# A change to a kernel

A Trainium2 kernel in raw Bass. Each change is traced through the code before it is run; then its result is given, and at the end why.

## The inputs

From the reference program:

~~~python
kernel_name = 'mk_flamingo_gated_d4_seqx_r4_60af94'
~~~

The reference program's inputs, by name, type and shape:

~~~text
x: float32 [8, 256, 256]
ctx_1024: float32 [8, 256, 256]
mask_Bx1xSxS2_bf0: bool [8, 1, 256, 256]
mask_Bx1xS2_ik1: int32 [8, 1, 256]
g_xattn: float32 [4]
g_ffn: float32 [4]
L0_xattn_Wq: float32 [256, 256]
L0_xattn_bq: float32 [256]
L0_xattn_Wk: float32 [256, 256]
L0_xattn_bk: float32 [256]
L0_xattn_Wv: float32 [256, 256]
L0_xattn_bv: float32 [256]
L0_xattn_Wo: float32 [256, 256]
L0_xattn_bo: float32 [256]
L0_ffn_Wg: float32 [256, 8]
L0_ffn_W1: float32 [8, 256, 1024]
L0_ffn_b1: float32 [8, 1024]
L0_ffn_W2: float32 [8, 1024, 256]
L0_ffn_b2: float32 [8, 256]
L0_ffn_Ws1: float32 [256, 1024]
L0_ffn_bs1: float32 [1024]
L0_ffn_Ws2: float32 [1024, 256]
L0_ffn_bs2: float32 [256]
L1_xattn_Wv: float32 [16, 16]
L1_xattn_Wk: float32 [16, 16]
L1_xattn_Wq: float32 [16, 16]
L1_xattn_Wo: float32 [256, 256]
L1_xattn_bo: float32 [256]
L1_ffn_W1: float32 [4, 256, 1024]
L1_ffn_b1: float32 [4, 1024]
L1_ffn_W2: float32 [4, 1024, 256]
L1_ffn_b2: float32 [4, 256]
L1_ffn_Wg: float32 [256, 4]
L1_ffn_bg: float32 [4]
L2_xattn_wq_w: float32 [256, 256]
L2_xattn_wq_b: float32 [256]
L2_xattn_wk_w: float32 [256, 256]
L2_xattn_wk_b: float32 [256]
L2_xattn_wv_w: float32 [256, 256]
L2_xattn_wv_b: float32 [256]
L2_xattn_wo_w: float32 [256, 256]
L2_xattn_wo_b: float32 [256]
L2_xattn_ln_g: float32 [256]
L2_xattn_ln_b: float32 [256]
L2_ffn_q_node_w: float32 [15, 256]
L2_ffn_q_node_b: float32 [15]
L2_ffn_q_w1: float32 [16, 256, 64]
L2_ffn_q_b1: float32 [16, 64]
L2_ffn_q_w2: float32 [16, 64, 256]
L2_ffn_q_b2: float32 [16, 256]
L2_ffn_k_node_w: float32 [15, 256]
L2_ffn_k_node_b: float32 [15]
L2_ffn_k_w1: float32 [16, 256, 64]
L2_ffn_k_b1: float32 [16, 64]
L2_ffn_k_w2: float32 [16, 64, 256]
L2_ffn_k_b2: float32 [16, 256]
L2_ffn_v_node_w: float32 [15, 256]
L2_ffn_v_node_b: float32 [15]
L2_ffn_v_w1: float32 [16, 256, 64]
L2_ffn_v_b1: float32 [16, 64]
L2_ffn_v_w2: float32 [16, 64, 256]
L2_ffn_v_b2: float32 [16, 256]
L3_xattn_Wq: float32 [256, 256]
L3_xattn_bq: float32 [256]
L3_xattn_Wk: float32 [256, 256]
L3_xattn_bk: float32 [256]
L3_xattn_Wv: float32 [256, 256]
L3_xattn_bv: float32 [256]
L3_xattn_Wo: float32 [256, 256]
L3_xattn_bo: float32 [256]
L3_xattn_g0: float32 [256]
L3_xattn_beta0: float32 [256]
L3_ffn_router_w: float32 [8, 256]
L3_ffn_router_b: float32 [8]
L3_ffn_w1: float32 [8, 256, 1024]
L3_ffn_b1: float32 [8, 1024]
L3_ffn_w2: float32 [8, 1024, 256]
L3_ffn_b2: float32 [8, 256]
L3_ffn_gamma: float32 [256]
L3_ffn_beta: float32 [256]
~~~

## The kernel

This version passes the check below. Parts that the changes do not touch are left out, as marked.

~~~python
from contextlib import ExitStack
import concourse.bass as bass
from concourse import mybir
P = 128
NBATCH, SEQ, D = 8, 256, 256
T = NBATCH * SEQ
NT = T // P
BLK = 512
NB = T // BLK
KD = D // P
H, HD = 16, 16
GH = P // HD
# ... lines 13 to 22 left out
AXX = mybir.AxisListType.X
# ... lines 24 to 54 left out
def wait(eng, sem, value):
    if not isinstance(value, int) or value > 0:
        eng.wait_ge(sem, value)
def decoder_kernel(nc, a, out):
    ctx = ExitStack()
    with ctx:
# ... lines 61 to 69 left out
        def psem(name):
            phase_sems.append(nc.alloc_semaphore(name=name))
            return phase_sems[-1]
# ... lines 73 to 77 left out
        xnT = sb("xnT", [P, KD, T])
# ... lines 79 to 86 left out
        qT = sb("qT", [P, KD, BLK])
        kT = sb("kT", [P, KD, BLK])
        prob = sb("prob", [P, 2, 2, 2, SEQ])
        probT = sb("probT", [P, 4, 2, SEQ])
# ... lines 91 to 95 left out
        negmax = sb("negmax", [P, 2, 2, 2])
        rowsum = sb("rowsum", [P, 2, 2, 2])
        rinv = sb("rinv", [P, 2, 2, 2])
# ... lines 99 to 109 left out
        ident = sb("ident", [P, P])
# ... lines 111 to 130 left out
        ps = ctx.enter_context(nc.psum_tensor("ps", [P, 8, 512], F32))
# ... lines 132 to 230 left out
        def transpose_pair(pe, bank, src):
            for k in range(KD):
                for t in range(2):
                    ins = pe.transpose(ps[:, bank, k * SEQ + t * P:k * SEQ + (t + 1) * P], src[:, t, k * P:(k + 1) * P], ident[:, :])
            return ins
        def store_T(act, dst, bank, blk, u):
            return act.activation(dst[:, :, ds(blk * BLK + u * SEQ, SEQ)],
                                  ps[:, bank, :].rearrange("p (k t) -> p k t", k=KD), ACT.Identity)
        def phase_setup():
# ... lines 240 to 243 left out
            turned = psem("setup_turned")
            kept = [psem(f"setup_kept{j}") for j in range(4)]
            nrm = Norm("setup_norm", 1, 4)
            xs4 = hbuf[:, 3072:4096].rearrange("p (t d) -> p t d", t=4)
# ... lines 248 to 323 left out
        def phase_heads(l, sync_tail):
            causal_l = l == 0
            slot = l % 2
            scale = HD ** -0.5 if l == 0 else D ** -0.5
# ... lines 328 to 339 left out
            maxed = psem(n + "maxed")
# ... lines 341 to 399 left out
            with nc.Block() as block:
# ... lines 401 to 404 left out
                def _(pool):
# ... lines 406 to 426 left out
                    def below_diagonal(b, k):
                        g, kt, p = st_tile(k)
# ... lines 429 to 460 left out
                def _(act):
                    def keep_keys(b, m):
# ... lines 463 to 466 left out
                        bias = col("L0_bk", m) if l == 0 else 0.0
                        act.activation(kT[:, m, :], ps[:, a_bank(f"K{m}", b), :], ACT.Identity, bias=bias).then_inc(a_free, 1)
                    def keep_queries(b, m):
                        blk = b // 2
                        act.wait_ge(a_full, a_no[f"Q{m}", b] + 1)
                        bias = col("L0_bq", m) if l == 0 else 0.0
# ... lines 473 to 503 left out
                    def exponentials(b, k):
                        g, kt, p = st_tile(k)
                        act.wait_ge(a_full, a_no["ST", b, k] + 1)
                        if b and k % 8 == 0:
                            act.wait_ge(a_full, a_no[f"AV{g}", b - 1] + 1)
                        q0 = first_q(kt)
                        act.activation(PT[:, k, :, q0:], ps[:, a_bank("ST", b, k), :].rearrange("p (h s) -> p h s", h=2)[:, :, q0:],
                                       ACT.Exp, scale=scale).then_inc(a_free, 1)
# ... lines 512 to 617 left out
                def _(pe):
# ... lines 619 to 648 left out
                    def attend(b, g):
                        bank = a_ready(f"AV{g}", b)
                        if causal_l:
                            pe.wait_ge(cut, 16 * b + 8 * g + 8)
                        else:
                            pe.wait_ge(a_free, a_no["ST", b, 8 * g + 7] + 1)
                        pe.wait_ge(a_free, a_no["V", b] + 1)
                        for half in range(2):
                            for kt in range(2):
                                q0 = first_q(kt)
                                for j in range(4):
                                    ins = pe.matmul(ps[2 * HD * j:2 * HD * (j + 1), bank, half * SEQ + q0:(half + 1) * SEQ],
                                                    va[b % 2][:, kt, g * GH + half * 4 + j, :],
                                                    PT[:, st_no(g, kt, 2 * half + j // 2), j % 2, q0:],
                                                    start=(kt == 0), stop=(kt == 1))
                        ins.then_inc(a_full, 1)
# ... lines 665 to 686 left out
                    def scores(b, j):
                        blk, u = b // 2, b % 2
                        if u == 0 and j == 0:
                            pe.wait_ge(km_in, 4 * blk + 4)
                            pe.wait_ge(a_free, a_no["Q1", b] + 1)
                        for k in (2 * j, 2 * j + 1):
                            qt, g, p = s_tile(k)
                            kk = keys(qt)
                            r = slice(p * 2 * HD, (p + 1) * 2 * HD)
                            bank = ps[:, d_ready("S", b, k), :].rearrange("p (h s) -> p h s", h=2)
                            ins = pe.matmul(bank[:, :, 0:kk], qTb[blk % 2][r, g, u * SEQ + qt * P:u * SEQ + (qt + 1) * P],
                                            kmb[blk % 2][r, :, g, u * SEQ:u * SEQ + kk], start=True, stop=not causal_l)
                            if not causal_l:
                                ins.then_inc(d_full, 1)
# ... lines 701 to 706 left out
                    def scores_T(b, j):
# ... lines 708 to 713 left out
                        for e in range(2):
                            for part in range(2):
                                for k in two:
                                    g, kt, p = st_tile(k)
# ... lines 718 to 773 left out
        def phase_experts(l, func, gi, keep, prefetch):
# ... lines 775 to 785 left out
            s_full = psem(n + "s_full")
# ... lines 787 to 796 left out
            n_full = psem(n + "n_full")
            xT_in = psem(n + "xT_in")
# ... lines 799 to 807 left out
            got = [psem(n + f"got{v}") for v in range(2)]
# ... lines 809 to 811 left out
            t_full = psem(n + "t_full")
            t_in = psem(n + "t_in")
# ... lines 814 to 828 left out
            early = nc.alloc_sbuf_tensor_at(f"{n}hidden", [P, NF, BLK], F32, offset=places["prob"])
# ... lines 830 to 853 left out
            with nc.Block() as block:
# ... lines 855 to 1099 left out
                def _(act):
# ... lines 1101 to 1118 left out
                    def rows_in(s):
                        act.wait_ge(g_full, s + 1)
                        act.activation(xgT, ps[:, 6, 0:KD * FINE].rearrange("p (k t) -> p k t", k=KD), ACT.Identity).then_inc(g_in, 1)
# ... lines 1122 to 1128 left out
                    def norm_T(blk):
                        for u in range(2):
                            act.wait_ge(n_full, blk * 2 + u + 1)
                            store_T(act, xnT, 7 - u, blk, u).then_inc(xT_in, 1)
# ... lines 1133 to 1151 left out
                def _(pe):
# ... lines 1153 to 1157 left out
                    for j in range(NT // 2):
                        wait(pe, r_in, max(0, j - 3))
# ... lines 1160 to 1176 left out
                    def shared_block(blk, u, hT):
# ... lines 1178 to 1184 left out
                        for tp in range(2):
                            wait(pe, s_in, blk * 2)
# ... lines 1187 to 1192 left out
                            ins.then_inc(s_full, 1)
                    def key_value(e):
                        for i in range(2):
                            if e >= 2:
                                pe.wait_ge(t_in, 2 * (e - 2) + i + 1)
# ... lines 1198 to 1201 left out
                            ins.then_inc(t_full, 1)
# ... lines 1203 to 1219 left out
                    def ring_step(s, v, k, last):
# ... lines 1221 to 1232 left out
                        wait(pe, y_out[v], k)
# ... lines 1234 to 1240 left out
                    def norm_T(blk):
                        for u in range(2):
                            if u == 0:
                                pe.wait_ge(nrm.link, nrm.done(blk, 0))
                            wait(pe, xT_in, max(0, blk * 2 + u - 1))
# ... lines 1246 to 1249 left out
                            ins.then_inc(n_full, 1)
# ... lines 1251 to 1262 left out
                    if not shared:
                        product(NB - 1)
                        pe.wait_ge(t_in, 4 * NB)
# ... lines 1266 to 1275 left out
        def phase_resident(l, func, gi, keep, prefetch):
# ... lines 1277 to 1294 left out
            n_full = psem(n + "n_full")
            xT_in = psem(n + "xT_in")
# ... lines 1297 to 1304 left out
            got = [psem(n + f"got{v}") for v in range(2)]
            added = psem(n + "added")
            nrm = Norm(n + "norm", 1, 4)
            t_full = psem(n + "t_full")
            t_in = psem(n + "t_in")
# ... lines 1310 to 1347 left out
            with nc.Block() as block:
                @block.vector
                def _(dve):
# ... lines 1351 to 1438 left out
                    def key_value_bias(blk):
                        dve.wait_ge(t_in, blk * 4 + 4)
# ... lines 1441 to 1447 left out
                    def combine(blk):
                        v = blk % 2
                        dve.wait_ge(got[v], 16 * n_ch * (blk // 2 + 1))
# ... lines 1451 to 1468 left out
                def _(sp):
# ... lines 1470 to 1482 left out
                    def load_result(blk):
                        v = blk % 2
                        wait(sp, added, n_ch * max(0, blk - 1))
                        for c in range(n_ch):
                            rows = a["yg"][c * T + blk * BLK:c * T + (blk + 1) * BLK]
                            sp.dma_start(gat[v][:, c * 4:(c + 1) * 4, :], rows.rearrange("(t p) d -> p t d", p=P)).then_inc(got[v], 16)
# ... lines 1489 to 1536 left out
                def _(act):
                    for j in range(NT // 2):
                        act.wait_ge(r_full, j + 1)
                        act.activation(x_rows[:, 2 * j:2 * j + 2, :], ps[:, j % 4, :].rearrange("p (t d) -> p t d", t=2),
                                       ACT.Identity).then_inc(r_in, 1)
                    def key_value(e):
                        for i, x in enumerate((keys[:, 2 * e:2 * e + 2, :], values[e // 4][:, e % 4 * 2:e % 4 * 2 + 2, :])):
                            act.wait_ge(t_full, 2 * e + i + 1)
                            act.activation(x, ps[:, (2 * e + i) % 4, :].rearrange("p (t d) -> p t d", t=2), ACT.Identity).then_inc(t_in, 1)
                    def product(blk):
                        act.wait_ge(kv_full, blk + 1)
                        act.activation(kv_all[:, blk, :], ps[:, 4 + blk % 2, :], ACT.Identity).then_inc(kv_in, 1)
                    def rows_in(s):
                        act.wait_ge(g_full, s + 1)
                        act.activation(xgT, ps[:, 6, 0:KD * FINE].rearrange("p (k t) -> p k t", k=KD), ACT.Identity).then_inc(g_in, 1)
                    def ring_step(s, v, k, last):
                        act.wait_ge(ld_b[v], k * 32 + 32)
                        for f in range(NF):
                            act.wait_ge(h_full, s * NF + (f + 1))
                            act.activation(hs[:, f, :], hidden(f), func, bias=b1_sb[:, v, f:f + 1]).then_inc(h_in, 1)
                        if not last:
                            rows_in(s + 1)
                    def norm_T(blk):
                        for u in range(2):
                            act.wait_ge(n_full, blk * 2 + u + 1)
                            store_T(act, xnT, 7 - u, blk, u).then_inc(xT_in, 1)
# ... lines 1563 to 1573 left out
                def _(pe):
# ... lines 1575 to 1579 left out
                    for j in range(NT // 2):
                        wait(pe, r_in, max(0, j - 3))
# ... lines 1582 to 1598 left out
                    def key_value(e):
                        for i in range(2):
                            if e >= 2:
                                pe.wait_ge(t_in, 2 * (e - 2) + i + 1)
# ... lines 1603 to 1606 left out
                            ins.then_inc(t_full, 1)
# ... lines 1608 to 1624 left out
                    def ring_step(s, v, k, last):
# ... lines 1626 to 1637 left out
                        wait(pe, y_out[v], k)
# ... lines 1639 to 1645 left out
                    def norm_T(blk):
                        for u in range(2):
                            if u == 0:
                                pe.wait_ge(nrm.link, nrm.done(blk, 0))
                            wait(pe, xT_in, max(0, blk * 2 + u - 1))
# ... lines 1651 to 1654 left out
                            ins.then_inc(n_full, 1)
# ... lines 1656 to 1664 left out
                    pe.wait_ge(t_in, 4 * NB)
# ... lines 1666 to 1671 left out
        def phase_linear(sync_tail):
# ... lines 1673 to 1680 left out
            o_full = psem(n + "o_full")
            o_in = psem(n + "o_in")
            n_full = psem(n + "n_full")
            xT_in = psem(n + "xT_in")
# ... lines 1685 to 1688 left out
            ts4, xs4 = (hbuf[:, i * 1024:(i + 1) * 1024].rearrange("p (t d) -> p t d", t=4) for i in range(2))
            xb = wbuf[:, 0].rearrange("p (t d) -> p t d", t=NT)
            with nc.Block() as block:
# ... lines 1692 to 1719 left out
                def _(act):
                    def norm_T(blk):
                        for u in range(2):
                            act.wait_ge(n_full, blk * 2 + (u + 1))
                            store_T(act, xnT, 7 - u, blk, u).then_inc(xT_in, 1)
                    def body(blk, first):
                        for m in range(KD):
                            act.wait_ge(q_full, blk * 2 + (m + 1))
                            act.activation(qT[:, m, :], ps[:, m, :], ACT.Identity, bias=col("L2_bq", m)).then_inc(q_in, 1)
                        for u in range(2):
                            act.wait_ge(c_full, blk * 2 + (u + 1))
                            act.activation(kT[:, :, u * SEQ:(u + 1) * SEQ], ps[:, 4 + u, :].rearrange("p (m q) -> p m q", m=KD),
                                           ACT.Identity).then_inc(c_in, 1)
# ... lines 1733 to 1736 left out
                def _(dve):
# ... lines 1738 to 1740 left out
                    dve.tensor_reduce(anym[:, 0, :], mask8, AXX, ALU.max).then_inc(poison, 1)
# ... lines 1742 to 1747 left out
                    with dve.Fori(0, NB) as blk:
                        dve.wait_ge(pre, blk * 2 + 2)
                        for u in range(2):
                            dve.wait_ge(o_full, blk * 2 + (u + 1))
# ... lines 1752 to 1755 left out
                            ins.then_inc(o_in, 1)
                        dve.wait_ge(o_in, blk * 2 + 2)
# ... lines 1758 to 1763 left out
                        wait(dve, xT_in, blk * 2)
                        nrm.result(dve, blk, 0, lambda t: xs4[:, t, :], xp)
                @block.tensor
                def _(pe):
                    def norm_T(blk):
                        pe.wait_ge(nrm.link, nrm.done(blk, 0))
                        for u in range(2):
                            transpose_pair(pe, 7 - u, xs4[:, 2 * u:2 * u + 2, :]).then_inc(n_full, 1)
                    def body(blk, first):
                        for m in range(KD):
                            for k in range(KD):
                                ins = pe.matmul(ps[:, m, :], wq[:, k, m * P:(m + 1) * P], xnT[:, k, ds(blk * BLK, BLK)],
# ... lines 1776 to 1779 left out
                        for u in range(2):
                            for m in range(KD):
                                ins = pe.matmul(ps[:, 4 + u, m * SEQ:(m + 1) * SEQ], kv[:, u, m * P:(m + 1) * P],
                                                qT[:, m, u * SEQ:(u + 1) * SEQ], start=True, stop=True)
                            ins.then_inc(c_full, 1)
                        wait(pe, o_in, blk * 2)
                        for u in range(2):
                            pe.wait_ge(c_in, blk * 2 + (u + 1))
                            for t in range(2):
                                for m in range(KD):
                                    ins = pe.matmul(ps[:, 2 + u, t * D:(t + 1) * D], kT[:, m, u * SEQ + t * P:u * SEQ + (t + 1) * P],
                                                    wo[:, m, :], start=(m == 0), stop=(m == 1))
                            ins.then_inc(o_full, 1)
# ... lines 1793 to 1796 left out
        class Single:
            def __init__(self, n):
                self.s_full = psem(n + "s_full")
                self.maxed = psem(n + "maxed")
                self.e_in = psem(n + "e_in")
                self.p_full = psem(n + "p_full")
                self.p_in = psem(n + "p_in")
            def scores(self, pe, blk):
                for u in range(2):
                    for qt in range(2):
                        for k in range(KD):
                            ins = pe.matmul(ps[:, 2 * u + qt, 0:SEQ], qT[:, k, u * SEQ + qt * P:u * SEQ + (qt + 1) * P],
                                            kT[:, k, u * SEQ:(u + 1) * SEQ], start=(k == 0), stop=(k == KD - 1))
                        ins.then_inc(self.s_full, 1)
            def turn(self, pe, blk):
                for u in range(2):
                    pe.wait_ge(self.e_in, blk * 4 + (2 * u + 2))
                    for kt in range(2):
                        for qt in range(2):
                            ins = pe.transpose(ps[:, 6 + u, kt * SEQ + qt * P:kt * SEQ + (qt + 1) * P],
                                               prob[:, u, qt, 0, kt * P:(kt + 1) * P], ident[:, :])
                    ins.then_inc(self.p_full, 1)
            def exps(self, act, blk, from_psum):
                for u in range(2):
                    for qt in range(2):
                        act.wait_ge(self.maxed, blk * 4 + (2 * u + qt + 1))
                        dst = prob[:, u, qt, 0, :]
                        src = ps[:, 2 * u + qt, 0:SEQ] if from_psum else prob[:, u, qt, 1, :]
                        act.activation(dst, src, ACT.Exp, bias=negmax[:, u, qt, 0:1], accum_out=rowsum[:, u, qt, 0:1]).then_inc(self.e_in, 1)
            def turned(self, act, blk):
                for u in range(2):
                    act.wait_ge(self.p_full, blk * 2 + (u + 1))
                    act.activation(probT[:, u].rearrange("p a b -> p (a b)"), ps[:, 6 + u, :], ACT.Identity).then_inc(self.p_in, 1)
        vtok = rowsF[:, 4:8, :]
        def phase_trees(sync_tail):
# ... lines 1832 to 1855 left out
            got = [psem(n + f"got{r}") for r in range(2)]
            got_v = [psem(n + f"got_v{blk}") for blk in range(NB)]
            t_full = psem(n + "t_full")
            t_in = psem(n + "t_in")
            o_full = psem(n + "o_full")
            o_in = psem(n + "o_in")
            rg = psem(n + "rg")
            n_full = psem(n + "n_full")
# ... lines 1864 to 1870 stand in the diff
            decs, chA, chB = (hb(i * LT * NLEAF, LT * NLEAF).rearrange("p (t l) -> p t l", l=NLEAF) for i in range(3))
            o = 3 * LT * NLEAF
            chosen, s1, s2, tmp = (hb(o + i * LT * NPAIR, LT * NPAIR) for i in range(4))
            o += 4 * LT * NPAIR
            pq, pn, pa, pb = (hb(o + i * PT, PT) for i in range(4))
            flags = hb(o + 4 * PT, 2 * LT).rearrange("p (t f) -> p t f", f=2)
            upper, ones = oT[:, 0, 0:P], oT[:, 0, P:2 * P]
            stepno = dec[:, :, :, :].rearrange("p a b c -> p (a b c)")[:, 0:TSTEPS]
# ... lines 1879 to 1887 left out
            prob_flat = prob[:, :, :, :, :].rearrange("p a b c s -> p (a b c s)")
            probT_flat = probT[:, :, :, :].rearrange("p a b s -> p (a b s)")
            att_flat = attw[:, 0].rearrange("p w k n -> p (w k n)")
            q_flat, k_flat = (x[:, :, :].rearrange("p k t -> p (k t)") for x in (qT, kT))
# ... lines 1892 to 1904 left out
            def out_tile(r, t):
                if r == 1:
                    b, j = t // 4, t % 4
                    return xnT[:, j // 2, b * BLK + (j % 2) * D:b * BLK + (j % 2 + 1) * D]
                return (hbuf if r == 0 else vbuf)[:, t * D:(t + 1) * D]
            def turn_outputs(pe, bank, r, t0):
                for k in range(KD):
                    for t in range(2):
                        ins = pe.transpose(ps[:, bank, k * SEQ + t * P:k * SEQ + (t + 1) * P], out_tile(r, t0 + t)[:, k * P:(k + 1) * P], ident[:, :])
                return ins
# ... lines 1915 to 1935 left out
            with nc.Block() as block:
                @block.vector
                def _(dve):
# ... lines 1939 to 1969 left out
                    step(dve.tensor_reduce(flags[:, :, 0], first, AXX, ALU.add))
                    step(dve.tensor_reduce(flags[:, :, 1], second, AXX, ALU.add))
# ... lines 1972 to 1993 left out
                    step(dve.tensor_reduce(pn, below, AXX, ALU.add))
# ... lines 1995 to 2003 left out
                    step(dve.tensor_reduce(flags[:, :, 0], by_tree(tmp, NPAIR), AXX, ALU.add))
# ... lines 2005 to 2011 left out
                    step(dve.tensor_reduce(pair_of, wide.rearrange("p (s e) -> p s e", e=NPAIR), AXX, ALU.add))
# ... lines 2013 to 2016 left out
                    def rows_in(s):
                        if not isinstance(s.s, int) or s.s <= 2:
                            dve.wait_ge(ld_w2[s.r], 16)
                        e = s.expert(dve)
                        wait(dve, y_full, s.g - 2)
                        dve.tensor_copy(w1s[s.v3], w1r[s.r][:, ds(e, 1), :][:, 0, :])
                        dve.wait_ge(g_full, s.g + 1)
                        dve.tensor_copy(xT[s.v3], ps[:, s.v3, 0:D])
                        dve.tensor_scalar(flagT[s.v3][0:NPART], ps[0:NPART, s.v3, D:D + SUB], own[:, s.r:s.r + 1], None, ALU.mult).then_inc(x_in, 1)
                    def ring_step(at_step):
                        s = at_step(2)
                        if s.r < TREES:
                            rows_in(s)
# ... lines 2030 to 2042 stand in the diff
                            dve.wait_ge(rg, blk * 4 + (2 * u + 2))
                            dve.wait_ge(o_full, blk * 2 + (u + 1))
# ... lines 2045 to 2052 stand in the diff
                        wait(dve, n_full, blk * 2)
                        nrm.result(dve, blk, 0, lambda t: xs4[:, t, :], xp)
                @block.sync
                def _(sp):
                    sp.dma_start(lead[:, 0:P + TREES], a["leafm"]).then_inc(ld_leafm, 16)
                    sp.dma_start(b2x, a["L2_b2r"]).then_inc(ld_b2, 16)
                    def load_tree(r):
                        sp.dma_start(wbuf[:, r % 2, :], a["L2_rec"][r, :, 0:REC]).then_inc(ld_w2[r], 16)
# ... lines 2061 to 2066 left out
                    for i, src in enumerate((b2_mid, b2_low)):
                        sp.dma_start(b2T[(i + 1) * NFLAG:(i + 2) * NFLAG], src).then_inc(placed, 16)
                    sp.wait_ge(placed, 32)
                    def load_rows_of(s):
                        wait(sp, g_full, s.g - (ROUND - 1))
# ... lines 2072 to 2089 left out
                def _(pool):
# ... lines 2091 to 2106 left out
                    for r in range(TREES):
                        for v in range(ROUND):
                            pool.wait_ge(y_st[v], len(range(v, TSTEPS * (r + 1), ROUND)) * 16)
                        for t in range(NT):
                            pool.indirect_dma_start(out_tile(r, t), None, a[f"yt{r}"],
                                                    bass.IndirectOffsetOnAxis(rowt[:, t * TREES + r:t * TREES + r + 1], 0)).then_inc(got[r] if r < 2 else got_v[t // 4], 16)
# ... lines 2113 to 2115 left out
                def _(act):
                    act.wait_ge(blank, 1)
                    act.wait_ge(ld_b2, 16)
                    act.activation(b2T[0:NFLAG], b2x, ACT.Identity).then_inc(part, 1)
                    act.wait_ge(part, 2)
                    act.activation(b2_mid, b2x, ACT.Identity).then_inc(part, 1)
                    act.wait_ge(part, 4)
                    act.activation(b2_low, b2x, ACT.Identity).then_inc(part, 1)
                    for j in range(NT // 2):
                        act.wait_ge(r_full, j + 1)
                        for t in range(2):
                            ins = act.activation(x_row(2 * j + t)[:, 0:D], ps[:, j % 4, t * D:(t + 1) * D], ACT.Identity)
                        ins.then_inc(r_in, 1)
                    act.wait_ge(ld_leafm, 16)
                    act.activation(leafm[0:NPART], leafm_ld, ACT.Identity).then_inc(leafm_in, 1)
                    act.wait_ge(ld_b1, 16)
                    act.wait_ge(link, T_STEPS)
                    def hidden(s):
                        e = s.expert(act)
                        wait(act, y_full, s.g - 2)
                        act.wait_ge(h_full, s.g + 1)
                        act.activation(hid[s.v3], ps[:, 3 + s.v3, 0:SUB], ACT.Relu, bias=b1c[:, s.r, ds(e, 1)]).then_inc(h_in, 1)
                    def outputs(s):
                        act.wait_ge(y_full, s.g + 1)
                        if not isinstance(s.k, int) or s.k:
                            act.wait_ge(y_st[s.v], s.k * 16)
                        act.activation(y_sb[s.v], ps[:, 3 + s.v3, SUB:SUB + D], ACT.Identity).then_inc(y_out, 1)
                    def ring_step(at_step):
                        s = at_step(1)
                        if s.r < TREES:
                            hidden(s)
                        outputs(at_step(0))
# ... lines 2148 to 2166 stand in the diff
                @block.tensor
                def _(pe):
                    go = E0 - 1 + E1
                    for t in range(NT):
                        q = t % (NT // 2) * TREES * NODES
                        for k in range(KD):
                            ins = pe.matmul(ps[:, 4 + t // (NT // 2), q:q + TREES * NODES], xnT[:, k, t * P:(t + 1) * P],
                                            gatew[:, k, go:go + TREES * NODES], start=(k == 0), stop=(k == KD - 1))
                    ins.then_inc(nodes, 1)
                    for j in range(NT // 2):
                        wait(pe, r_in, max(0, j - 3))
                        for t in range(2):
                            for k in range(KD):
                                o = t * D + k * P
                                ins = pe.transpose(ps[:, j % 4, o:o + P], xnT[:, k, (2 * j + t) * P:(2 * j + t + 1) * P], ident[:, :])
# ... lines 2182 to 2186 left out
                    def rows_T(s):
                        pe.wait_ge(ld_g[s.v], s.k * 16 + 16)
                        for k in range(KD):
                            pe.transpose(ps[:, s.v3, k * P:(k + 1) * P], rows[s.v][:, k * P:(k + 1) * P], ident[:, :])
                        pe.transpose(ps[0:NPART, s.v3, D:D + SUB], rows[s.v][:, D:ROW], ident[:, :]).then_inc(g_full, 1)
                    def first_product(s):
                        pe.wait_ge(x_in, s.g + 1)
                        wait(pe, y_out, s.g - 2)
# ... lines 2195 to 2203 left out
                        pe.matmul(y, flagT[s.v3], b2T.rearrange("p (e d) -> p e d", e=NPAIR)[:, ds(e, 1), :][:, 0, :], start=False, stop=True).then_inc(y_full, 1)
                    def ring_step(at_step):
                        coming, near = at_step(2), at_step(1)
                        if coming.r < TREES:
                            rows_T(coming)
                        if near.r < TREES:
                            first_product(near)
                        second_product(at_step(0))
                    def norm_T(blk):
# ... lines 2213 to 2219 stand in the diff
                        pe.wait_ge(ld_w2[r], 16)
                    pe.wait_ge(link, T_STEPS)
                    rows_T(Step(0, 0, 0, 0))
                    rows_T(Step(0, 0, 1, 0))
# ... lines 2224 to 2248 stand in the diff
        def phase_padded(sync_tail):
            n = "L3a_"
            wq, wk, wv, wo = (attw[:, 1, i] for i in range(4))
            wvT, wvo = attw[:, 0, 0], attw[:, 0, 1]
            bv_cols = attw[:, 0, 2, :, 0:P]
            padm, pada = wbuf[:, 2, 0:T], wbuf[:, 2, T:2 * T]
            padi = hbuf[:, 0:T].bitcast(I32)
# ... lines 2256 to 2261 left out
            s_full = psem(n + "s_full")
            mskd = psem(n + "masked")
            maxed = psem(n + "maxed")
            e_in = psem(n + "e_in")
            p_full = psem(n + "p_full")
            p_in = psem(n + "p_in")
            o_full = psem(n + "o_full")
            o_in = psem(n + "o_in")
# ... lines 2270 to 2274 left out
            n_full = psem(n + "n_full")
            xT_in = psem(n + "xT_in")
# ... lines 2277 to 2284 left out
            with nc.Block() as block:
# ... lines 2286 to 2299 left out
                def _(act):
                    def queries(blk):
                        for m in range(KD):
                            act.wait_ge(q_full, blk * 4 + (m + 1))
                            act.activation(qT[:, m, :], ps[:, m, :], ACT.Identity, bias=qbias[:, 2 + m:3 + m], scale=D ** -0.5).then_inc(q_in, 1)
                    def keys(blk):
                        for m in range(KD):
                            act.wait_ge(q_full, blk * 4 + (2 + m + 1))
                            act.activation(kT[:, m, :], ps[:, 2 + m, :], ACT.Identity, bias=col("L3_bk", m)).then_inc(q_in, 1)
                    def values(blk, u):
                        act.wait_ge(v_full, blk * 2 + (u + 1))
                        act.activation(v_tok[blk % 2][:, 2 * u:2 * u + 2, :], ps[:, 6 + u, :].rearrange("p (t d) -> p t d", t=2), ACT.Identity).then_inc(v_in, 1)
                    def exponentials(blk, u):
                        act.wait_ge(maxed, blk * 2 + (u + 1))
                        for qt in range(2):
                            ins = act.activation(prob[:, u, qt, 0, :], prob[:, u, qt, 1, :], ACT.Exp, bias=negmax[:, u, qt, 0:1],
                                                 accum_out=rowsum[:, u, qt, 0:1])
                        ins.then_inc(e_in, 1)
                    def turned(blk):
                        for u in range(2):
                            act.wait_ge(p_full, blk * 2 + (u + 1))
                            act.activation(probT[:, u].rearrange("p a b -> p (a b)"), ps[:, u, :], ACT.Identity).then_inc(p_in, 1)
                    def norm_T(blk):
                        for u in range(2):
                            act.wait_ge(n_full, blk * 2 + (u + 1))
                            store_T(act, xnT, 6 + u, blk, u).then_inc(xT_in, 1)
                    def high(j):
# ... lines 2327 to 2329 left out
                        act.activation(wbuf_r[1][:, q], wbuf[:, LAST_LOAD[0], q], ACT.Identity).then_inc(w_hi, 1)
                    act.wait_ge(w_full, 1)
                    act.activation(wvT, ps[:, 6, :].rearrange("p (k d) -> p k d", k=KD), ACT.Identity).then_inc(w_in, 1)
                    act.wait_ge(b_full, 1)
                    act.activation(bv_cols, ps[:, 7, 0:KD * P].rearrange("p (k d) -> p k d", k=KD), ACT.Identity).then_inc(b_in, 1)
                    queries(0)
                    act.wait_ge(w_full, 2)
                    act.activation(wvo, ps[:, 6, :].rearrange("p (k d) -> p k d", k=KD), ACT.Identity).then_inc(w_in, 1)
# ... lines 2338 to 2340 left out
                    for blk in range(NB):
# ... lines 2342 to 2344 left out
                        exponentials(blk, 0)
                        if more:
                            keys(blk + 1)
                        exponentials(blk, 1)
                        if more:
                            values(blk + 1, 0)
                        turned(blk)
# ... lines 2352 to 2358 left out
                def _(dve):
# ... lines 2360 to 2367 left out
                    def mask(blk):
                        for u in range(2):
                            sc = prob[:, u, :, 1, :]
                            pm, pa = (x[:, blk * BLK + u * SEQ:blk * BLK + (u + 1) * SEQ].unsqueeze(1).broadcast_to([P, 2, SEQ]) for x in (padm, pada))
                            done = (blk * 2 + u) * 2
                            dve.wait_ge(s_full, blk * 2 + (u + 1))
# ... lines 2374 to 2377 left out
                            dve.tensor_reduce(negmax[:, u, :, 0], sc, AXX, ALU.max, negate=True).then_inc(maxed, 1)
                    def outputs(blk):
                        for u in range(2):
                            dve.wait_ge(e_in, blk * 2 + (u + 1))
                            dve.reciprocal(rinv[:, u, :, 0], rowsum[:, u, :, 0]).then_inc(inv, 1)
                            dve.wait_ge(inv, blk * 2 + (u + 1))
                            dve.wait_ge(o_full, blk * 2 + (u + 1))
                            for t in range(2):
                                ins = dve.scalar_tensor_tensor(ts4[:, 2 * u + t, :], ps[:, 2 + u, t * D:(t + 1) * D], rinv[:, u, t, 0:1],
                                                               rowsA[:, 1, :], ALU.mult, ALU.add)
                            ins.then_inc(o_in, 1)
                        dve.wait_ge(o_in, blk * 2 + 2)
# ... lines 2390 to 2408 left out
                def _(pe):
                    def project(blk):
                        for j in range(4):
                            m = j % 2
                            w, src = (wq, xnT) if j < 2 else (wk, ctxT)
                            if j >= 2 and blk >= 2:
                                pe.wait_ge(o_in, (blk - 2) * 2 + (j - 2 + 1))
# ... lines 2416 to 2419 left out
                    def values(blk, u):
                        if blk:
                            pe.wait_ge(v_in, (blk - 1) * 2 + (u + 1))
                        if blk >= 3:
                            pe.wait_ge(xT_in, (blk - 3) * 2 + (u + 1))
# ... lines 2425 to 2430 left out
                    def scores(blk):
                        pe.wait_ge(q_in, blk * 4 + 4)
                        for u in range(2):
                            for qt in range(2):
                                for k in range(KD):
                                    ins = pe.matmul(ps[:, 4 + u, qt * SEQ:(qt + 1) * SEQ], qT[:, k, u * SEQ + qt * P:u * SEQ + (qt + 1) * P],
                                                    kT[:, k, u * SEQ:(u + 1) * SEQ], start=(k == 0), stop=(k == KD - 1))
                            ins.then_inc(s_full, 1)
                    def turn(blk):
                        if blk + 1 < NB:
                            pe.wait_ge(q_in, (blk + 1) * 4 + 2)
                        for u in range(2):
                            pe.wait_ge(e_in, blk * 2 + (u + 1))
                            for kt in range(2):
                                for qt in range(2):
                                    ins = pe.transpose(ps[:, u, kt * SEQ + qt * P:kt * SEQ + (qt + 1) * P],
                                                       prob[:, u, qt, 0, kt * P:(kt + 1) * P], ident[:, :])
                            ins.then_inc(p_full, 1)
                    def attend(blk):
                        if blk + 1 < NB:
                            pe.wait_ge(q_in, (blk + 1) * 4 + 4)
                        elif blk:
                            pe.wait_ge(o_in, blk * 2)
                        pe.wait_ge(v_in, blk * 2 + 2)
                        for u in range(2):
                            pe.wait_ge(p_in, blk * 2 + (u + 1))
                            for t in range(2):
                                for kt in range(2):
                                    ins = pe.matmul(ps[:, 2 + u, t * D:(t + 1) * D], probT[:, u, kt, t * P:(t + 1) * P],
                                                    v_tok[blk % 2][:, 2 * u + kt, :], start=(kt == 0), stop=(kt == 1))
                            ins.then_inc(o_full, 1)
                    def norm_T(blk):
                        pe.wait_ge(nrm.link, nrm.done(blk, 0))
                        pe.wait_ge(v_in, min(blk + 3, NB) * 2)
                        if blk:
                            pe.wait_ge(xT_in, blk * 2)
                        for u in range(2):
# ... lines 2468 to 2471 left out
                            ins.then_inc(n_full, 1)
# ... lines 2473 to 2508 left out
        def phase_last():
# ... lines 2510 to 2523 left out
            with nc.Block() as block:
# ... lines 2525 to 2549 left out
                def _(act):
                    def high(blk):
                        b = ds(blk * BLK, BLK)
                        act.activation(ctxT_r[:, :, b], xnT[:, :, b], ACT.Identity).then_inc(x_hi, 1)
                    def body(blk, last):
                        for f in range(NF):
                            act.wait_ge(h_full, blk * NF + (f + 1))
                            act.activation(hT[:, f, :], ps[:, f % 4, :], ACT.Relu, bias=col("L3_b1", f)).then_inc(h_in, 1)
                            act.wait_ge(h_in, blk * NF + (f + 1))
                            act.activation(hh[:, f, :], hT[:, f, :], ACT.Identity).then_inc(hid_hi, 1)
# ... lines 2560 to 2566 left out
                def _(dve):
# ... lines 2568 to 2570 left out
                    def low(blk):
                        b = ds(blk * BLK, BLK)
                        dve.wait_ge(x_hi, blk + 1)
                        dve.tensor_tensor(xnT_r[:, :, b], xnT[:, :, b], ctxT_r[:, :, b], ALU.subtract).then_inc(x_lo, 1)
# ... lines 2575 to 2596 left out
                def _(pe):
                    with pe.Fori(0, NB) as blk:
# ... lines 2599 to 2608 left out
                        for u in range(2):
                            wait(pe, y_in, blk * 2)
# ... lines 2611 to 2727 left out
~~~

## The check

Each version is built for the chip and then run in the instruction-level simulator with its race detector on. The run must end, and the outputs must be finite and agree with the reference within bounds. A version can fail by a data race, a semaphore race, a deadlock, NaN or inf, wrong values, a read of memory that it has not written, or a refusal by the build. The simulator fills memory that was never written with NaN and refuses most reads of bytes that still belong to an earlier tile. The race detector takes semaphore waits and drains, with what follows from them, as order. Queue order serves between TensorE's matmuls and transposes, except in the row-tile case below; on another engine it does not order a compute instruction's write after an earlier compute instruction's read, whatever the distance. It also counts as data races, when nothing orders them, two engines on one PSUM bank and 32-partition quadrant, reads included; two matmuls from different row tiles of one tiling mode into one bank and quadrant; and two Pool instructions in which different Q7 cores both read or both write the same 16 partitions, the cores being counted from each operand's start partition. A wait on an engine's compute instruction covers its earlier compute instructions. Most reads of SBUF or PSUM bytes last written under another tensor's name are refused, padding included.

## Change 1, to the kernel above

~~~diff
--- before.py
+++ after.py
@@ -1864,7 +1864,8 @@
             xT_in = psem(n + "xT_in")
             nrm = Norm(n + "norm", 1, 4)
             xs4 = wbuf[:, 0, 0:1024].rearrange("p (t d) -> p t d", t=4)
-            at = Single(n)
+            s_full, maxed, e_in = (psem(n + x) for x in ("s_full", "maxed", "e_in"))
+            p_full, p_in = psem(n + "p_full"), psem(n + "p_in")
             LT, PT = TREES * NT, NPAIR * TREES
             def hb(o, w):
                 return hbuf[:, o:o + w]
@@ -2030,13 +2031,15 @@
                     rows_in(Step(0, 0, 0, 0))
                     rows_in(Step(0, 0, 1, 0))
                     ring(dve, ring_step)
+                    def maxima(blk):
+                        for u in range(2):
+                            dve.wait_ge(s_full, blk * 2 + (u + 1))
+                            wait(dve, e_in, blk * 2 - 1 + u)
+                            dve.tensor_reduce(negmax[:, u, :, 0], ps[:, 2 + u, :].rearrange("p (q k) -> p q k", q=2), AXX, ALU.max, negate=True).then_inc(maxed, 1)
+                    maxima(0)
                     for blk in range(NB):
                         for u in range(2):
-                            for qt in range(2):
-                                dve.wait_ge(at.s_full, blk * 4 + (2 * u + qt + 1))
-                                dve.tensor_reduce(negmax[:, u, qt, 0:1], ps[:, 2 * u + qt, 0:SEQ], AXX, ALU.max, negate=True).then_inc(at.maxed, 1)
-                        for u in range(2):
-                            dve.wait_ge(at.e_in, blk * 4 + (2 * u + 2))
+                            dve.wait_ge(e_in, blk * 2 + (u + 1))
                             dve.reciprocal(rinv[:, u, :, 0], rowsum[:, u, :, 0]).then_inc(rg, 1)
                             dve.wait_ge(rg, blk * 4 + (2 * u + 1))
                             dve.tensor_scalar(rinv[:, u, :, 1], rinv[:, u, :, 0], gate(4 + 2), None, ALU.mult).then_inc(rg, 1)
@@ -2045,8 +2048,10 @@
                             xp = x_pair(blk, u)
                             for t in range(2):
                                 x = xp(t)[:, 0, :]
-                                ins = dve.scalar_tensor_tensor(x, ps[:, 4 + u, t * D:(t + 1) * D], rinv[:, u, t, 1:2], x, ALU.mult, ALU.add)
+                                ins = dve.scalar_tensor_tensor(x, ps[:, 6 + u, t * D:(t + 1) * D], rinv[:, u, t, 1:2], x, ALU.mult, ALU.add)
                             ins.then_inc(o_in, 1)
+                        if blk + 1 < NB:
+                            maxima(blk + 1)
                         dve.wait_ge(o_in, blk * 2 + 2)
                         xp = x_tile(blk)
                         nrm.statistics(dve, blk, 0, xp)
@@ -2148,19 +2153,34 @@
                     def norm_T(blk):
                         for u in range(2):
                             act.wait_ge(n_full, blk * 2 + (u + 1))
-                            store_T(act, xnT, 6 + u, blk, u).then_inc(xT_in, 1)
+                            store_T(act, xnT, 4 + u, blk, u).then_inc(xT_in, 1)
                     hidden(Step(0, 0, 0, 0))
                     ring(act, ring_step)
                     for v in range(ROUND):
                         act.wait_ge(y_st[v], len(range(v, TOTAL, ROUND)) * 16)
+                    def rows_in(blk, i):
+                        for u in range(2):
+                            act.wait_ge(t_full, blk * 4 + (2 * i + u + 1))
+                            act.activation((qT, kT)[i][:, :, u * SEQ:(u + 1) * SEQ], ps[:, u, :].rearrange("p (k t) -> p k t", k=KD),
+                                           ACT.Identity, scale=(1.0 if i else D ** -0.5)).then_inc(t_in, 1)
+                    def exponentials(blk, u):
+                        act.wait_ge(maxed, blk * 2 + (u + 1))
+                        for qt in range(2):
+                            ins = act.activation(prob[:, u, qt, 0, :], ps[:, 2 + u, qt * SEQ:(qt + 1) * SEQ], ACT.Exp, bias=negmax[:, u, qt, 0:1],
+                                                 accum_out=rowsum[:, u, qt, 0:1])
+                        ins.then_inc(e_in, 1)
+                    def turned(blk):
+                        for u in range(2):
+                            act.wait_ge(p_full, blk * 2 + (u + 1))
+                            act.activation(probT[:, u].rearrange("p a b -> p (a b)"), ps[:, 4 + u, :], ACT.Identity).then_inc(p_in, 1)
+                    for i in range(2):
+                        rows_in(0, i)
                     for blk in range(NB):
-                        for i, dst in enumerate((qT, kT)):
-                            for u in range(2):
-                                act.wait_ge(t_full, blk * 4 + (2 * i + u + 1))
-                                act.activation(dst[:, :, u * SEQ:(u + 1) * SEQ], ps[:, 2 * i + u, :].rearrange("p (k t) -> p k t", k=KD),
-                                               ACT.Identity, scale=(1.0 if i else D ** -0.5)).then_inc(t_in, 1)
-                        at.exps(act, blk, True)
-                        at.turned(act, blk)
+                        for u in range(2):
+                            exponentials(blk, u)
+                            if blk + 1 < NB:
+                                rows_in(blk + 1, u)
+                        turned(blk)
                         if blk:
                             norm_T(blk - 1)
                     norm_T(NB - 1)
@@ -2213,7 +2233,39 @@
                         pe.wait_ge(nrm.link, nrm.done(blk, 0))
                         wait(pe, xT_in, blk * 2)
                         for u in range(2):
-                            transpose_pair(pe, 6 + u, xs4[:, 2 * u:2 * u + 2, :]).then_inc(n_full, 1)
+                            transpose_pair(pe, 4 + u, xs4[:, 2 * u:2 * u + 2, :]).then_inc(n_full, 1)
+                    def turn_rows(blk):
+                        for i in range(2):
+                            for u in range(2):
+                                wait(pe, t_in, blk * 4 + 2 * i + u - 1)
+                                turn_outputs(pe, u, i, blk * 4 + 2 * u).then_inc(t_full, 1)
+                    def scores(blk):
+                        pe.wait_ge(t_in, blk * 4 + 4)
+                        wait(pe, e_in, blk * 2)
+                        for u in range(2):
+                            for qt in range(2):
+                                for k in range(KD):
+                                    ins = pe.matmul(ps[:, 2 + u, qt * SEQ:(qt + 1) * SEQ], qT[:, k, u * SEQ + qt * P:u * SEQ + (qt + 1) * P],
+                                                    kT[:, k, u * SEQ:(u + 1) * SEQ], start=(k == 0), stop=(k == KD - 1))
+                            ins.then_inc(s_full, 1)
+                    def turn(blk):
+                        wait(pe, xT_in, max(0, blk - 1) * 2)
+                        for u in range(2):
+                            pe.wait_ge(e_in, blk * 2 + (u + 1))
+                            for kt in range(2):
+                                for qt in range(2):
+                                    ins = pe.transpose(ps[:, 4 + u, kt * SEQ + qt * P:kt * SEQ + (qt + 1) * P],
+                                                       prob[:, u, qt, 0, kt * P:(kt + 1) * P], ident[:, :])
+                            ins.then_inc(p_full, 1)
+                    def attend(blk):
+                        wait(pe, o_in, blk * 2)
+                        for u in range(2):
+                            pe.wait_ge(p_in, blk * 2 + (u + 1))
+                            for t in range(2):
+                                for kt in range(2):
+                                    ins = pe.matmul(ps[:, 6 + u, t * D:(t + 1) * D], probT[:, u, kt, t * P:(t + 1) * P],
+                                                    out_tile(2, blk * 4 + 2 * u + kt), start=(kt == 0), stop=(kt == 1))
+                            ins.then_inc(o_full, 1)
                     pe.wait_ge(leafm_in, 1)
                     pe.wait_ge(placed, 32)
                     for r in range(2):
@@ -2224,25 +2276,18 @@
                     first_product(Step(0, 0, 0, 0))
                     ring(pe, ring_step)
                     pe.wait_ge(y_out, TOTAL)
+                    for i in range(2):
+                        pe.wait_ge(got[i], NT * 16)
+                    turn_rows(0)
+                    scores(0)
                     for blk in range(NB):
-                        wait(pe, at.e_in, blk * 4)
-                        for i in range(2):
-                            pe.wait_ge(got[i], NT * 16)
-                            for u in range(2):
-                                turn_outputs(pe, 2 * i + u, i, blk * 4 + 2 * u).then_inc(t_full, 1)
-                        pe.wait_ge(t_in, blk * 4 + 4)
-                        at.scores(pe, blk)
-                        wait(pe, xT_in, max(0, blk - 1) * 2)
-                        at.turn(pe, blk)
+                        if blk + 1 < NB:
+                            turn_rows(blk + 1)
+                        turn(blk)
                         pe.wait_ge(got_v[blk], 64)
-                        wait(pe, o_in, blk * 2)
-                        for u in range(2):
-                            pe.wait_ge(at.p_in, blk * 2 + (u + 1))
-                            for t in range(2):
-                                for kt in range(2):
-                                    ins = pe.matmul(ps[:, 4 + u, t * D:(t + 1) * D], probT[:, u, kt, t * P:(t + 1) * P],
-                                                    out_tile(2, blk * 4 + 2 * u + kt), start=(kt == 0), stop=(kt == 1))
-                            ins.then_inc(o_full, 1)
+                        attend(blk)
+                        if blk + 1 < NB:
+                            scores(blk + 1)
                         if blk:
                             norm_T(blk - 1)
                     norm_T(NB - 1)
~~~

### Trace

1. The hunks, in order.
- Setup: `at = Single(n)` becomes five local semaphores: `s_full, maxed, e_in, p_full, p_in`.
- Vector: new `maxima(blk)` reduces banks 2 and 3 into `negmax[:, u, :, 0]`. It is called once before the loop and then as `maxima(blk + 1)` after the residual adds. `e_in` wait values rise by two per block instead of four.
- Vector: the attention result is read from bank 6+u instead of 4+u.
- Scalar: `norm_T` reads bank 4+u. New `rows_in`, `exponentials` and `turned` use banks u, 2+u and 4+u. `rows_in(blk + 1, u)` sits between the exponentials.
- Tensor: `norm_T` writes 4+u. New `turn_rows` (banks 0, 1), `scores` (2, 3), `turn` (4, 5) and `attend` (6, 7).
- Tensor loop: `turn_rows(0)` and `scores(0)` come first; each trip then runs turn_rows(blk+1), turn, attend, scores(blk+1), norm_T(blk-1).

2. Sizes: T=2048, BLK=512, NB=4. `scores` puts two 256-column fp32 halves into one bank, 512 columns, exactly one bank. The qt=0 group is finished before the `start` of qt=1 clears the bank's bits. The Trainium skill's PSUM page says that only bits are cleared, not data, so the first half survives. `attend` nests t outside kt, and its groups also close in turn.

3. Banks 0 and 1. Does `wait(pe, t_in, blk * 4 + 2 * i + u - 1)` free the right bank?
- Block 0: values -1, 0, 1, 2. Transpose i=1,u=0 reuses bank 0 after `t_in` 1, its first evacuation; i=1,u=1 reuses bank 1 after 2.
- Block 1: 3, 4, 5, 6. Bank 0 was last evacuated by increment 3 and bank 1 by 4.
- Block 3: 11, 12, 13, 14, the same pattern.
Scalar evacuates in order i, u, so the counts match. Before the first use, `pe.wait_ge(y_out, TOTAL)` stands. Every output follows a second product, whose first product waited `x_in`, so Vector's reads of `ps[:, s.v3, ...]` are covered.

4. `qT` and `kT` have one copy. Can `rows_in(1, 0)` overwrite `qT` while `scores(0)` for u=1 still reads it? `exponentials(0, 0)` proves only `s_full` 1. However, `rows_in` also waits `t_full` 5, raised by `turn_rows(1)`, which Tensor issues after all of `scores(0)`. The TensorE page states that matmuls start and end in program order, so `t_full` 5 implies both score groups ended. `kT` has the same cover through `t_full` 7. In the other direction, `scores(blk)` waits `t_in` blk*4+4.

5. Banks 2 and 3. `scores(1)` waits `e_in` 2, meaning both `exponentials(0, u)` finished. Each followed its `maxed`, so Vector's reduce is finished as well. Within a block Scalar reads bank 2+u only after `maxed` blk*2+u+1; Vector may then be on bank 3 while Scalar is on bank 2, which are different banks. Last use, `scores(3)`: `e_in` 6. The order is complete.

6. `negmax`, `rowsum`, `rinv`.
- `maxima(1)` waits `e_in` 1 for u=0 and 2 for u=1: the readers of exactly those columns. For block 0 the values -1 and 0 are skipped by `wait`, and no exponential precedes.
- `rowsum[:, u]` for block 1 is written after `maxed` 3+u. `maxima(1)` stands behind both reciprocals of block 0 on Vector, and a wait on an engine's compute instruction covers its earlier compute instructions.
- `rinv` column 0 is rewritten after `rg` blk*4+2u+2 was waited; column 1 after `dve.wait_ge(o_in, blk * 2 + 2)`. Those waits still stand. `rg` gains 4 per block as before.

7. Banks 4 and 5 are shared by `turn` and `norm_T`.
- `turn(1)`: wait value 0. The only prior content is `turn(0)`, and `attend(0)` already waited `p_in` 1 and 2.
- `norm_T(0)` in trip 1: bank 4 holds `turn(1)`; `attend(1)` waited `p_in` 3 and 4.
- `turn(2)`: `xT_in` 2, so Scalar's `norm_T(0)` has read both banks.
- `turn(3)`: `xT_in` 4. Final `norm_T(3)`: `xT_in` 6 plus `p_in` 8 earlier.
For `turn(0)`, the ring's use of banks 3 to 5 ended by `y_out` TOTAL. No pair is open.

8. Banks 6 and 7: `attend(blk)` waits `o_in` blk*2, which is Vector's two adds of the previous block. Vector waits `o_full` blk*2+u+1. `norm_T` no longer touches these banks. Earlier users in lines 2182 to 2186 and around the setup are left out; nothing is concluded from them.

9. `prob` and `probT`. Exponentials of block 1 wait `maxed` 3, hence `s_full` 3, hence `scores(1)`, issued after `turn(0)`; the reads of `prob` have ended. `turned(1)` waits `p_full` 3, from `turn(1)` after `attend(0)`, which closes `probT`.

10. Gathered rows. `out_tile(1, t)` lies in `xnT` of its own block. Could `store_T` for a block overwrite rows not yet turned? Turning runs one block ahead, while `norm_T(blk)` writes only block blk, after its attention. `got[0]` and `got[1]` are waited to NT*16 = 256 before `turn_rows(0)`; `got_v[blk]` still precedes `attend(blk)`. Scalar's `y_st` waits still precede its first `qT` write, so aliases of these buffers keep that fence.

11. Deadlock, trip 0. Tensor in `turn_rows(1)` needs `t_in` up to 6, i.e. `rows_in(1, 0)`, which needs `maxed` 1 from the already issued `scores(0)`, and `t_full` 5 and 6, whose own waits are 3 and 4. Then `turn(0)` needs `e_in` 2, `attend(0)` needs `p_in` 2, and `scores(1)` needs `t_in` 8, from `rows_in(1, 1)`, placed before `turned(0)`. Vector adds after `o_full`, then waits `s_full` 3 in `maxima(1)`; `scores(1)` does not need block 0's norm.
Trip 1: `norm_T(0)` on Tensor needs `nrm.link` of Vector's trip 0, which passes once `scores(1)` ran. Vector's trip 1 waits `s_full` 5 from `scores(2)`, issued before `norm_T(0)`, then `n_full` 2 from that `norm_T(0)`. Scalar's `norm_T(0)` follows `turned(1)`.
Trip 3: no lookahead; `norm_T(2)`, then `norm_T(3)`. Every chain points backwards.

12. Values and names. The scale stays D**-0.5 for i=0 and 1.0 for i=1. The output layout [P, 2] of the reduce matches the input viewed as (q, k). Scalar's `rows_in` is local to its function and does not replace Vector's. All new PSUM reads are on Scalar or Vector, one PSUM tensor input each. Visible uses of `at.` are all removed.

13. No fault was met. The riskiest access is the overwrite of single-buffered `qT` by `rows_in(blk + 1, 0)` during the block's second score group, closed by `act.wait_ge(t_full, blk * 4 + (2 * i + u + 1))` behind `scores` in Tensor order. The forecast is a pass, with the remaining doubt in the left-out lines.

Verdict before the run: it passes the check (chance of passing: 90 in 100).

### Result

The version passed the check. It also gave the right result on a Trainium2 chip.

## Why change 1 passed

A near version failed with a data race:

~~~text
PsumBankConflict: PSUM bank conflict (core 0): PE WRITE(ps) and the earlier Activation READ(ps) both use PSUM bank 4, partitions 0-31, and nothing orders them: the earlier instruction is Activation instruction #1245 and engine PE is only synchronized with Activation instructions through #1244.
Prior Instruction I-14335 : ACT Activation wait:S[L2f_n_full]>=5 out=[dt.float32@xnT_set+1024:[[4096, 128], [2048, 2], [1, 256]]] in=[dt.float32@ps_set+2048:[[4096, 128], [1, 512]], 0, 1, 0] func=ActivationFunctionType.Identity  update:S[L2f_xT_in]++1
[cut]
~~~

From that version to this one:

~~~diff
--- before.py
+++ after.py
@@ -2232,4 +2232,5 @@
                     def norm_T(blk):
                         pe.wait_ge(nrm.link, nrm.done(blk, 0))
+                        wait(pe, xT_in, blk * 2)
                         for u in range(2):
                             transpose_pair(pe, 4 + u, xs4[:, 2 * u:2 * u + 2, :]).then_inc(n_full, 1)
~~~

The easiest place to break is the tail of the Tensor stream, where `norm_T(blk - 1)` with blk = 3 is followed at once by `norm_T(NB - 1)`. Both write banks 4 and 5, and no `turn` or `attend` stands between them. `pe.wait_ge(nrm.link, nrm.done(blk, 0))` orders Tensor after Vector. The line that also orders it after Scalar is `wait(pe, xT_in, blk * 2)`: at blk = 3 it waits for 6, so `store_T` of block 2 has finished reading both banks.

The near version lacks that one line. Its message names a Scalar read waiting for `n_full` 5, which is blk = 2, u = 0. The input offset 2048 is 4 × 512, bank 4, and the output offset 1024 is 2 × 512, block 2. The message does not number the PE write. It is likely the first transpose of `norm_T(3)`, since earlier calls are separated by `turn`, whose own `xT_in` wait covers the older stores.

The deciding rule, two engines unordered on one PSUM bank and quadrant, comes from the message. The Trainium skill's PSUM page states the same hazard and says that the hardware does not arbitrate.

The trace in hindsight. The forecast was right. Step 7 decided it: "Final `norm_T(3)`: `xT_in` 6" is 3 × 2, the value missing in the near version. Step 13 ranked the `qT` overwrite as riskiest. That access is closed as stated (`t_full` 5 follows both groups of `scores(0)`), but the near run broke at bank 4, which step 7 had covered without quoting the line. Recounted and correct: `t_in` 3 to 6 for block 1, `e_in` 6 before `scores(3)`, `rg` 4 per block. Step 8 left the earlier users of banks 6 and 7 open because of lines left out; the passing run settles that for the checker.

To carry over. When a software pipeline moves a stage to other PSUM banks, check the final calls after the loop, where two uses of one bank stand back to back without the stage that separates them elsewhere. Each must be ordered after the last read of the bank, by semaphore waits or drains with what follows from them.
